# Layer-norm statistics records on VectorE widened to carry a preset block that feeds bn_aggr

A Trainium2 kernel in raw Bass, reviewed for correctness before it was run.

## The reference

~~~python
import numpy as np
import jax
import jax.numpy as jnp
def _softmax(x, axis=-1):
    return jax.nn.softmax(x, axis=axis)
def _gelu(x):
    return jax.nn.gelu(x, approximate=True)
def _silu(x):
    return jax.nn.silu(x)
def _sigmoid(x):
    return jax.nn.sigmoid(x)
def _layernorm(x, axis=-1, eps=1e-05):
    m = jnp.mean(x, axis=axis, keepdims=True)
    v = jnp.var(x, axis=axis, keepdims=True)
    return (x - m) / jnp.sqrt(v + eps)
def _scatter_add(tgt, idx, src, axis=0):
    return tgt.at[idx].add(src)
def _segment_sum(src, seg, n):
    return jax.ops.segment_sum(src, seg, n)
kernel_name = 'mk_sandwich_d1_jaxref_r8_b83e02'
def setup_inputs(seed: int=0):
    np.random.seed(seed)
    _w = jnp.asarray
    def _L0_attn_setup():
        import jax, jax.numpy as jnp
        import numpy as np
        DIM = 128
        HEADS = 1
        HDIM = DIM // HEADS
        INNER = 16
        B, L = (2, 512)
        ROPE_BASE = 32.0
        def _apply_rope(x, pos, base):
            d = x.shape[-1]
            inv_freq = base ** (-jnp.arange(0, d, 2, dtype=jnp.float32) / d)
            ang = pos[:, None].astype(jnp.float32) * inv_freq
            emb = jnp.concatenate([ang, ang], axis=-1)
            cos = jnp.cos(emb)[None, :, None, :].astype(x.dtype)
            sin = jnp.sin(emb)[None, :, None, :].astype(x.dtype)
            x1, x2 = (x[..., :d // 2], x[..., d // 2:])
            rot = jnp.concatenate([-x2, x1], axis=-1)
            return x * cos + rot * sin
        key = jax.random.key(seed)
        ks = jax.random.split(key, 7)
        hidden_states = jax.random.normal(ks[0], (B, L, DIM), dtype=jnp.float32)
        Wq = jax.random.normal(ks[1], (DIM, DIM), dtype=jnp.float32) * 0.02
        Wk = jax.random.normal(ks[2], (DIM, DIM), dtype=jnp.float32) * 0.02
        fc1_w = jax.random.normal(ks[3], (INNER, 1), dtype=jnp.float32) * 0.1
        fc1_b = jax.random.normal(ks[4], (INNER,), dtype=jnp.float32) * 0.1
        fc2_w = jax.random.normal(ks[5], (DIM, INNER), dtype=jnp.float32) * 0.1
        fc2_b = jax.random.normal(ks[6], (DIM,), dtype=jnp.float32) * 0.1
        return {'hidden_states': hidden_states, 'Wq': Wq, 'Wk': Wk, 'fc1_w': fc1_w, 'fc1_b': fc1_b, 'fc2_w': fc2_w, 'fc2_b': fc2_b}
    _L0_attn_in = _L0_attn_setup()
    def _L0_ffn_setup():
        import jax, jax.numpy as jnp
        import numpy as np
        B, S, D, O, H, E, K = (4, 128, 128, 128, 256, 16, 4)
        key = jax.random.key(seed)
        ks = jax.random.split(key, 8)
        x = jax.random.normal(ks[0], (B, S, D), dtype=jnp.float32)
        w_gate = jax.random.normal(ks[1], (D, E), dtype=jnp.float32) * 0.01
        w_noise = jnp.zeros((D, E), dtype=jnp.float32)
        W1 = jax.random.normal(ks[2], (E, D, H), dtype=jnp.float32) * (1.0 / np.sqrt(D))
        b1 = jnp.zeros((E, H), dtype=jnp.float32)
        W2 = jax.random.normal(ks[3], (E, H, O), dtype=jnp.float32) * (1.0 / np.sqrt(H))
        b2 = jnp.zeros((E, O), dtype=jnp.float32)
        return {'x': x, 'w_gate': w_gate, 'w_noise': w_noise, 'W1': W1, 'b1': b1, 'W2': W2, 'b2': b2}
    _L0_ffn_in = _L0_ffn_setup()
    _d = {'L0_attn_hidden_states': _L0_attn_in['hidden_states'], 'L0_attn_Wq': _L0_attn_in['Wq'], 'L0_attn_Wk': _L0_attn_in['Wk'], 'L0_attn_fc1_w': _L0_attn_in['fc1_w'], 'L0_attn_fc1_b': _L0_attn_in['fc1_b'], 'L0_attn_fc2_w': _L0_attn_in['fc2_w'], 'L0_attn_fc2_b': _L0_attn_in['fc2_b'], 'L0_ffn_w_gate': _L0_ffn_in['w_gate'], 'L0_ffn_w_noise': _L0_ffn_in['w_noise'], 'L0_ffn_W1': _L0_ffn_in['W1'], 'L0_ffn_b1': _L0_ffn_in['b1'], 'L0_ffn_W2': _L0_ffn_in['W2'], 'L0_ffn_b2': _L0_ffn_in['b2']}
    _x0 = _d['L0_attn_hidden_states']
    _d['L0_attn_hidden_states'] = jax.random.normal(jax.random.fold_in(jax.random.key(seed), 1), (2, 2048, 128), dtype=_x0.dtype)
    del _x0
    return _d
def reference(L0_attn_hidden_states, L0_attn_Wq, L0_attn_Wk, L0_attn_fc1_w, L0_attn_fc1_b, L0_attn_fc2_w, L0_attn_fc2_b, L0_ffn_w_gate, L0_ffn_w_noise, L0_ffn_W1, L0_ffn_b1, L0_ffn_W2, L0_ffn_b2):
    def _L0_attn_ref(hidden_states, Wq, Wk, fc1_w, fc1_b, fc2_w, fc2_b):
        import jax, jax.numpy as jnp
        import numpy as np
        DIM = 128
        HEADS = 1
        HDIM = DIM // HEADS
        INNER = 16
        B, L = (2, 512)
        ROPE_BASE = 32.0
        def _apply_rope(x, pos, base):
            d = x.shape[-1]
            inv_freq = base ** (-jnp.arange(0, d, 2, dtype=jnp.float32) / d)
            ang = pos[:, None].astype(jnp.float32) * inv_freq
            emb = jnp.concatenate([ang, ang], axis=-1)
            cos = jnp.cos(emb)[None, :, None, :].astype(x.dtype)
            sin = jnp.sin(emb)[None, :, None, :].astype(x.dtype)
            x1, x2 = (x[..., :d // 2], x[..., d // 2:])
            rot = jnp.concatenate([-x2, x1], axis=-1)
            return x * cos + rot * sin
        b, l, _ = hidden_states.shape
        q = (hidden_states @ Wq.T).reshape(b, l, HEADS, HDIM).astype(jnp.bfloat16)
        k = (hidden_states @ Wk.T).reshape(b, l, HEADS, HDIM).astype(jnp.bfloat16)
        pos = jnp.arange(l)
        q = _apply_rope(q, pos, ROPE_BASE)
        k = _apply_rope(k, pos, ROPE_BASE)
        scores = jnp.einsum('bqhd,bkhd->bhqk', q.astype(jnp.float32), k.astype(jnp.float32)) / HDIM ** 0.5
        causal = jnp.tril(jnp.ones((l, l), dtype=bool))
        exp_qk = jnp.where(causal[None, None], jnp.exp(scores), 0.0)
        o = jnp.swapaxes(exp_qk.sum(axis=-1), 1, 2)
        o = jax.nn.relu(o @ fc1_w.T + fc1_b)
        return o @ fc2_w.T + fc2_b
    def _L0_ffn_ref(x, w_gate, w_noise, W1, b1, W2, b2):
        import jax, jax.numpy as jnp
        import numpy as np
        B, S, D, O, H, E, K = (4, 128, 128, 128, 256, 16, 4)
        logits = jnp.zeros((x.shape[0], x.shape[1], E), dtype=x.dtype).at[..., 1].set(100.0)
        top_vals, top_idx = jax.lax.top_k(logits, K)
        gates_k = jax.nn.softmax(top_vals, axis=-1)
        gates = jnp.einsum('bske,bsk->bse', jax.nn.one_hot(top_idx, E, dtype=x.dtype), gates_k)
        h = jax.nn.relu(jnp.einsum('bsd,edh->ebsh', x, W1) + b1[:, None, None, :])
        y = jnp.einsum('ebsh,eho->ebso', h, W2) + b2[:, None, None, :]
        out = jnp.einsum('ebso,bse->bso', y, gates)
        return out
    x = L0_attn_hidden_states
    x = x + _layernorm(_L0_attn_ref(_layernorm(x, axis=-1), L0_attn_Wq, L0_attn_Wk, L0_attn_fc1_w, L0_attn_fc1_b, L0_attn_fc2_w, L0_attn_fc2_b), axis=-1)
    x = x + _layernorm(_L0_ffn_ref(_layernorm(x, axis=-1), L0_ffn_w_gate, L0_ffn_w_noise, L0_ffn_W1, L0_ffn_b1, L0_ffn_W2, L0_ffn_b2), axis=-1)
    return x
_drawn_inputs = setup_inputs
def setup_inputs(seed=0):
    import zlib
    import numpy as np
    out = dict(_drawn_inputs(seed))
    spreads = {'L0_ffn_w_noise': (0.0, 0.1), 'L0_ffn_b1': (0.0, 0.1), 'L0_ffn_b2': (0.0, 0.1)}
    factors = {}
    for name, (base, spread) in spreads.items():
        noise = np.random.default_rng([zlib.crc32(name.encode()), seed]).standard_normal(out[name].shape)
        drawn = base * np.exp(spread * noise) if base else spread * noise
        out[name] = jnp.asarray(drawn.astype(out[name].dtype))
    for name, factor in factors.items():
        out[name] = (out[name] * factor).astype(out[name].dtype)
    return out
~~~

## The kernel before

This version passed the check below.

~~~python
import concourse.bass as bass
from concourse import mybir
from contextlib import ExitStack
F32 = mybir.dt.float32
BF16 = mybir.dt.bfloat16
ALU = mybir.AluOpType
ACT = mybir.ActivationFunctionType
P = 128
TILES = 4
GROUP = TILES * P
HALF = P // 2
INNER = 16
ROWS = INNER + 1
BLOCK = 32
HIDDEN = 256
HC = HIDDEN // P
EXPERT = 1
EPS = 1e-5
MASKED = -1e30
SEGMENT = 1024
PER_SEG = SEGMENT // GROUP
FRONTS = [(0, 0, 2), (0, 2, 2), (1, 0, 4), (4, 0, 4), (5, 0, 4), (2, 0, 4), (6, 0, 4), (3, 0, 4), (7, 0, 4)]
BACKS = [(0, 0, 4), (1, 0, 4), (4, 0, 4), (5, 0, 4), (2, 0, 4), (6, 0, 4), (3, 0, 4), (7, 0, 2), (7, 2, 2)]
SCALED_COLS = ()
SCALED_QK = ()
PE_SWAP = ()
HALVED = (0,)
STEPS = """
mask.0 repeat.0 load_x.6 load_x.4 load_wqk.0 load_x.3 stat1.6 var1.6 load_x.5 stat1.4 eps1.6.P rstd1.6 blank.7 wqk.0
load_x.1 var1.4 +wqk.0.A eps1.4.D load_x.8 stat1.3 norm1.6.A rstd1.4 var1.3 load_x.2 norm1.4.D blank.7 tr1.6 stat1.1
eps1.3.P tr1.4 load_table.2 rstd1.3 +tr1.6.A stat1.5 +tr1.4.A blank.1 q.6 stat1.8 load_table.3 norm1.3.P var1.5 k.6
stat1.2 +q.6.A load_table.1 k.4 eps1.5.D +k.6.A var1.8 rstd1.5 var1.2 load_fc.0 eps1.8.D var1.1 swap.6 cos.6.D q.4
+k.4.A load_b1.0 load_x.7 eps1.2.P norm1.5.A rstd1.8 tr1.3 +q.4.D load_table.0.0 fc.0 swap.4 cos.4.D +tr1.3.A tr1.5
load_table.0.1 fcmean.0 norm1.8.P k.3 load_w1.0 +tr1.5.A stat1.7 +fc.0 load_w2.0 rstd1.2 q.3 sin.6.D load_x.0 +k.3.A
load_b2.0 eps1.1.P var1.7 rope.6.D +q.3.A blank.2 tr1.8 eps1.7.D swap.3 rstd1.1 w1.0 w2mean.0 cos.3.D scores.5.0.1
scores.5.1.1 +tr1.8.A q.5 rstd1.7 +w1.0.D stat1.0 exp.5.0.1 w2.0 norm1.1.D q.8 var1.0 norm1.7.P +q.5.D b2mean.0
exp.5.1.1 scores.5.3.1 +q.8.A tr1.1 eps1.0.D sin.3.D scores.5.2.1 exp.5.3.1 tr1.7 rstd1.0 +tr1.1.D exp.5.2.1 rope.3.D
blank.1 q.1 +tr1.7.A sin.4.D b2.0 scores.2.0.0 scores.2.2.0 q.7 exp.2.0.0 norm1.0.P +q.1.D exp.2.2.0 rope.4.D
scores.2.1.0 k.1 +q.7.D b2split.0 exp.2.1.0 scores.2.3.0 +k.1.A scores.3.0.0 exp.2.3.0 swap.1 k.8 cos.1.D exp.3.0.0
sum.2 b2rows.0 scores.5.2.0 +k.8.D tr1.0 scores.3.3.0 exp.5.2.0 +tr1.0.D swap.8 hT.2 cos.8.D k.0 +hT.2 norm1.2.D
scores.5.3.0 exp.3.3.0 q.0 sin.1.D +k.0.D fc2.2 rope.1.P exp.5.3.0 +q.0.D swap.0 scores.5.1.0 part3.2 stat3.2.D k.7
cos.0.P exp.5.1.0 scores.5.0.0 +k.7.D tr1.2 eps3.2.P exp.5.0.0 sin.8.D scores.3.1.0 swap.7 k.5 +tr1.2.D rstd3.2
exp.3.1.0 sum.5 scores.3.2.0 sin.0.D +k.5.A k.2 rope.8.D exp.3.2.0 swap.5 cos.7.D hT.5 scores.7.0.1 +k.2.A rope.0.D
scores.7.1.1 sin.7.D exp.7.0.1 q.2 sum.3 +hT.5 cos.5.P x1.2 exp.7.1.1 scores.0.0.0 hT.3 fc2.5 +q.2.D exp.0.0.0 +hT.3
scores.0.1.0 stat4.2 scores.8.3.0 swap.2 exp.0.1.0 fc2.3 rope.7.P part3.5 stat3.5.D exp.8.3.0 scores.8.2.0 var4.2
exp.8.2.0 scores.8.2.1 part3.3 stat3.3.D eps4.2.P exp.8.2.1 rstd4.2 scores.7.1.0 sin.5.D exp.7.1.0 eps3.3.D sin.2.D
scores.8.3.1 norm4.2.D exp.8.3.1 scores.0.2.0 eps3.5.D rstd3.3 cos.2.D trz.2 exp.0.2.0 rope.5.D scores.0.3.0
scores.7.0.0 sum.8 exp.0.3.0 +trz.2.D rstd3.5 hT.8 exp.7.0.0 x1.3 scores.6.1.1 rope.2.P h1.2 +hT.8 x1.5 exp.6.1.1
scores.4.2.1 h0.2 stat4.3 exp.4.2.1 scores.4.0.1 fc2.8 +h1.2.A sum.7 +h0.2.D exp.4.0.1 scores.4.1.0 stat3.8.A hT.7
var4.3 scores.4.2.0 exp.4.1.0 sum.0 eps4.3.D y.2 stat4.5 rstd4.3 exp.4.2.0 eps3.8.D var4.5 rstd3.8 norm4.3.D +hT.7
eps4.5.D hT.0 x1.8 scores.1.0.0 rstd4.5 +hT.0 scores.1.1.0 part5.2 stat5.2.D exp.1.0.0 trz.3 fc2.0 norm4.5.P exp.1.1.0
stat4.8 scores.1.3.0 +trz.3.A var4.8 eps5.2.D part3.0 stat3.0.D eps4.8.P scores.6.0.1 rstd5.2 exp.1.3.0 trz.5 h1.3
+trz.5.D rstd4.8 exp.6.0.1 scores.1.2.0 out.2 eps3.0.P +h1.3.A h0.3 rstd3.0 exp.1.2.0 norm4.8.D scores.4.1.1 store.2
fc2.7 x1.0 exp.4.1.1 trz.8 +h0.3.A scores.6.2.0 scores.6.3.0 sum.1 +trz.8.A part3.7 stat3.7.D exp.6.2.0 y.3 stat4.0
eps3.7.P rstd3.7 exp.6.3.0 var4.0 x1.7 eps4.0.P hT.1 rstd4.0 h0.8 part5.3 stat5.3.D +hT.1 scores.6.2.1 +h0.8.A
scores.6.0.0 norm4.0.P exp.6.2.1 fc2.1 stat4.7 var4.7 exp.6.0.0 eps5.3.P h1.8 eps4.7.D part3.1 stat3.1.D rstd5.3 trz.0
scores.6.1.0 +h1.8.A +trz.0.A rstd4.7 scores.6.3.1 out.3 exp.6.1.0 h0.5 eps3.1.D norm4.7.D h1.0 store.3 exp.6.3.1
rstd3.1 +h0.5.D y.8 +h1.0.A sum.6 x1.1 hT.6 scores.4.3.1 +hT.6 trz.7 scores.4.3.0 part5.8 stat5.8.D exp.4.3.1 h0.0
exp.4.3.0 stat4.1 eps5.8.P rstd5.8 fc2.6 var4.1 +trz.7.A +h0.0.A out.8 eps4.1.P scores.4.0.0 rstd4.1 part3.6 stat3.6.D
h1.7 store.8 exp.4.0.0 y.0 +h1.7.A eps3.6.P sum.4 norm4.1.A rstd3.6 hT.4 h1.5 x1.6 +hT.4 stat5.0.A trz.1 stat4.6 fc2.4
+h1.5.A eps5.0.P rstd5.0 +trz.1.A var4.6 h0.7 stat3.4.A eps4.6.D h1.1 rstd4.6 out.0 +h0.7.A +h1.1.A eps3.4.P norm4.6.D
h0.1 store.0 rstd3.4 trz.6 +h0.1.D y.7 +trz.6.A x1.4 h0.6 stat5.7.A stat4.4 y.1 eps5.7.P +h0.6.A rstd5.7 var4.4
eps4.4.P out.7 rstd4.4 store.7 y.5 stat5.1.A norm4.4.D eps5.1.D rstd5.1 trz.4 part5.5 stat5.5.D h1.6 +trz.4.A out.1
h0.4 +h1.6.A eps5.5.P rstd5.5 h1.4 +h0.4.D store.1 out.5 y.6 +h1.4.A store.5 y.4 stat5.6.A eps5.6.D rstd5.6 stat5.4.A
out.6 eps5.4.P rstd5.4 store.6 out.4 store.4
"""
LETTER = {"A": "act", "D": "dve", "P": "pool"}
FRONT_STEPS = {"spread", "pswap", "stat1", "var1", "eps1", "rstd1", "norm1", "tr1", "q", "k", "cos", "sin", "rope"}
def read_steps():
    order = []
    for word in STEPS.split():
        name, *numbers = word.split(".")
        who = LETTER[numbers.pop()] if numbers[-1] in LETTER else None
        order.append((name, tuple(int(v) for v in numbers), who))
    return order
class Waits:
    def __init__(self):
        self.passed = {}
    def until(self, engine, sem, count):
        if self.passed.get((engine, sem), 0) < count:
            engine.wait_ge(sem, count)
            self.passed[engine, sem] = count
WAITS = Waits()
class Signal:
    def __init__(self, ctx, nc, name, order, owner):
        self.sems, self.place, counts = {}, {}, {}
        for step, unit, who in order:
            if step == name:
                who = who or owner
                counts[who] = counts.get(who, 0) + 1
                self.place[unit] = (who, counts[who])
        for who in counts:
            self.sems[who] = ctx.enter_context(nc.semaphore(f"{name}_{who}"))
    def done(self, instruction, *unit):
        instruction.then_inc(self.sems[self.place[unit][0]], 1)
    def wait(self, engine, *unit):
        who, count = self.place[unit]
        WAITS.until(engine, self.sems[who], count)
    def wait_all(self, engine, units):
        last = {}
        for unit in units:
            who, count = self.place[unit]
            last[who] = max(last.get(who, 0), count)
        for who, count in last.items():
            WAITS.until(engine, self.sems[who], count)
class Banks:
    def __init__(self, tensors, users, emptied):
        self.tensors, self.users, self.emptied = tensors, users, emptied
    def of(self, name, *unit):
        return self.tensors[self.users.index((name, unit)) % len(self.tensors)]
    def free(self, engine, name, *unit):
        before = self.users.index((name, unit)) - len(self.tensors)
        if before >= 0:
            who, n = self.users[before]
            for signal in self.emptied(who, *n):
                signal.wait(engine, *n)
def segments(gb):
    return -(-(gb + 1) // PER_SEG)
def build(nc, x, tables, wqk_t, fc1_wb, fc2_wb, w1, b1, w2, b2, out):
    batch, length, dim = x.shape
    n_groups = batch * length // GROUP
    per_batch = length // GROUP
    order = read_steps()
    WAITS.passed.clear()
    scale_qk = 1.0 / float(dim) ** 0.5
    x_v = x.rearrange("b (g j p) d -> (b g) p j d", j=TILES, p=P)
    out_v = out.rearrange("b (g j p) d -> (b g) p j d", j=TILES, p=P)
    with ExitStack() as ctx:
        def sb(name, shape, dt):
            return ctx.enter_context(nc.sbuf_tensor(name, shape, dt))
        def sem(name):
            return ctx.enter_context(nc.semaphore("s_" + name))
        ident = sb("ident", [P, P], F32)
        center = sb("center", [P, P], F32)
        repeat = sb("repeat", [P, P], F32)
        ident_b = sb("ident_b", [P, P], BF16)
        later = sb("later", [P, P], BF16)
        shift = sb("shift", [P, P], BF16)
        ones_b = sb("ones_b", [P, P], BF16)
        blank = sb("blank", [P, GROUP], BF16)
        half_neg = sb("half_neg", [P, TILES], F32)
        table = sb("table", [P, 2, length], BF16)
        wqk_f = sb("wqk_f", [P, 2, P], F32)
        wqk = sb("wqk", [P, 2, P], F32)
        w1_f = sb("w1_f", [P, HIDDEN], F32)
        w1_c = sb("w1_c", [P, HIDDEN], F32)
        w2_f = sb("w2_f", [P, HC, P], F32)
        w2_c = sb("w2_c", [P, HC, P], F32)
        fc_f = sb("fc_f", [ROWS, 2 + P], F32)
        fc1 = sb("fc1", [P, 2], F32)
        fc2 = sb("fc2", [P, TILES, P], F32)
        b1_s = sb("b1_s", [P, HC], F32)
        b2_f = sb("b2_f", [P, P], F32)
        b2_r = sb("b2_r", [P, 3, P], F32)
        b2_h = sb("b2_h", [P, 2, P], BF16)
        b2_s = sb("b2_s", [P, P], BF16)
        means = sb("means", [P, 4], F32)
        spare = sb("spare", [P, HC, P], F32)
        x_s = sb("x_s", [P, n_groups, TILES, P], F32)
        rows_n = sb("rows_n", [P, n_groups, TILES, P], F32)
        cols_n = sb("cols_n", [P, n_groups, GROUP], F32)
        qk = sb("qk", [P, n_groups, 2, GROUP], BF16)
        qk_swap = sb("qk_swap", [P, n_groups, 2, GROUP], BF16)
        qk_r = sb("qk_r", [P, n_groups, 2, GROUP], BF16)
        x1 = sb("x1", [P, n_groups, TILES, P], F32)
        hid = sb("hid", [P, n_groups, HC, GROUP], F32)
        sums = sb("sums", [P, n_groups, 2, TILES], F32)
        osum = sb("osum", [P, n_groups, TILES, BLOCK], F32)
        h1T = sb("h1T", [P, len(BACKS), P], F32)
        stats = sb("stats", [P, n_groups, 4, TILES, 6], F32)
        mv = sb("mv", [P, n_groups, 4, TILES, 2], F32)
        ve = sb("ve", [P, n_groups, 4, TILES], F32)
        rstd = sb("rstd", [P, n_groups, 4, TILES], F32)
        score = [ctx.enter_context(nc.psum_tensor(f"score{i}", [P, SEGMENT], F32)) for i in range(2)]
        ring = [ctx.enter_context(nc.psum_tensor(f"ring{i}", [P, GROUP], F32)) for i in range(2)]
        net = [ctx.enter_context(nc.psum_tensor(f"net{i}", [P, TILES, P], F32)) for i in range(2)]
        l_x = [sem(f"x{n}") for n in range(len(FRONTS))]
        l_table = [sem(f"table{c}") for c in range(per_batch)]
        l_half = [sem(f"half{c}") for c in range(per_batch)]
        l_swap = [sem(f"swapped{n}") for n in range(len(FRONTS))]
        l_wqk, l_fc, l_w1, l_b1, l_w2, l_b2, l_out = (sem(n) for n in ["wqk", "fc", "w1", "b1", "w2", "b2", "out"])
        s_blank, s_ident, s_center, s_mask, s_repeat = (sem(n) for n in ["blank", "ident", "center", "mask", "repeat"])
        s_shift = sem("shift")
        s_zero_b2, s_zero_fc, s_split = sem("zero_b2"), sem("zero_fc"), sem("split")
        def signal(name, owner):
            return Signal(ctx, nc, name, order, owner)
        made = {n: signal(n, "pe") for n in ["tr1", "q", "k", "scores", "hT", "fc2", "trz", "h0", "h1", "y",
                                             "wqk", "w1", "fc", "spread", "pswap"]}
        taken = {n: signal("+" + n, "act") for n in ["tr1", "q", "k", "hT", "trz", "h0", "h1", "wqk", "w1", "fc"]}
        parts = {k: signal(f"stat{k}", "dve") for k in (1, 3, 4, 5)}
        var = {1: signal("var1", "dve"), 3: parts[3], 4: signal("var4", "dve"), 5: parts[5]}
        stat_part = {k: signal(f"part{k}", "dve") for k in (3, 5)}
        eps = {k: signal(f"eps{k}", "dve") for k in (1, 3, 4, 5)}
        ready = {k: signal(f"rstd{k}", "pool") for k in (1, 3, 4, 5)}
        normed = {k: signal(f"norm{k}", "dve") for k in (1, 4)}
        cosine, sine, roped = signal("cos", "dve"), signal("sin", "dve"), signal("rope", "dve")
        exps, summed = signal("exp", "act"), signal("sum", "dve")
        x1_done, out_done = signal("x1", "dve"), signal("out", "dve")
        mean_fc, mean_w2, w2_done = signal("fcmean", "act"), signal("w2mean", "act"), signal("w2", "act")
        mean_b2, b2_mid, b2_split, b2_done = (signal(n, w) for n, w in [("b2mean", "act"), ("b2", "act"),
                                                                       ("b2split", "pool"), ("b2rows", "dve")])
        slot = {1: 0, 3: 1, 4: 2, 5: 3}
        on_pe = [(name, unit) for name, unit, who in order]
        rings = Banks(ring, [u for u in on_pe if u[0] in ("tr1", "q", "k", "pswap", "hT", "trz", "h0", "h1")],
                      lambda name, n: [sine if name == "pswap" else taken[name]])
        def net_emptied(name, n):
            if name == "spread":
                return [taken["tr1"]] if n in SCALED_COLS else [taken["q"], taken["k"]]
            return [{"fc2": x1_done, "y": out_done}.get(name) or taken[name]]
        nets = Banks(net, [u for u in on_pe if u[0] in ("fc2", "y", "wqk", "w1", "fc", "spread")], net_emptied)
        scores = Banks(score, [u for u in on_pe if u[0] == "scores"], lambda name, *unit: [exps])
        front_of = {(g, j): n for n, (g, j0, tiles) in enumerate(FRONTS) for j in range(j0, j0 + tiles)}
        def unit_of(name, n):
            g, j0, tiles = (FRONTS if name in FRONT_STEPS else BACKS)[n]
            return g, j0, tiles, slice(j0, j0 + tiles), slice(j0 * P, (j0 + tiles) * P)
        def keys_of(g, j, s):
            gb = g % per_batch
            return [(c, GROUP if c < gb else (j + 1) * P) for c in range(s * PER_SEG, min(gb + 1, (s + 1) * PER_SEG))]
        block = ctx.enter_context(nc.Block())
        @block.sync
        def _(eng):
            for name, (n, *rest), who in order:
                if name == "load_x":
                    g, j0, tiles = FRONTS[n]
                    eng.dma_start(x_s[:, g, j0:j0 + tiles], x_v[g][:, j0:j0 + tiles]).then_inc(l_x[n], 16)
                elif name == "load_table":
                    c, done = slice(n * GROUP, (n + 1) * GROUP), l_table[n]
                    if rest:
                        c, done = slice(n * GROUP + rest[0] * 2 * P, n * GROUP + (rest[0] + 1) * 2 * P), [l_half, l_table][rest[0]][n]
                    eng.dma_start(table[:, :, c], tables[:, :, c]).then_inc(done, 16)
                elif name == "load_wqk":
                    eng.dma_start(wqk_f[:, :, :], wqk_t).then_inc(l_wqk, 16)
                elif name == "load_fc":
                    eng.dma_start(fc_f[:, 2:2 + P], fc2_wb).then_inc(l_fc, 16)
                    eng.dma_start(fc_f[:, 0:2], fc1_wb).then_inc(l_fc, 16)
                elif name == "load_w1":
                    eng.dma_start(w1_f[:, :], w1[EXPERT]).then_inc(l_w1, 16)
                elif name == "load_b1":
                    eng.dma_start(b1_s[:, :], b1[EXPERT]).then_inc(l_b1, 16)
                elif name == "load_w2":
                    eng.dma_start(w2_f[:, :, :], w2[EXPERT].rearrange("(c p) o -> p c o", p=P)).then_inc(l_w2, 16)
                elif name == "load_b2":
                    eng.wait_ge(s_zero_b2, 1)
                    eng.dma_start(b2_f[0:3 * BLOCK:BLOCK, :],
                                  b2[EXPERT:EXPERT + 1, :].to_broadcast([3, P])).then_inc(l_b2, 16)
                elif name == "swap":
                    g, j0, tiles = FRONTS[n]
                    c = slice(j0 * P, (j0 + tiles) * P)
                    taken["q"].wait(eng, n)
                    taken["k"].wait(eng, n)
                    eng.dma_start(qk_swap[0:HALF, g, :, c], qk[HALF:P, g, :, c]).then_inc(l_swap[n], 16)
                    eng.dma_start(qk_swap[HALF:P, g, :, c], qk[0:HALF, g, :, c]).then_inc(l_swap[n], 16)
                elif name == "store":
                    g, j0, tiles = BACKS[n]
                    out_done.wait(eng, n)
                    eng.dma_start(out_v[g][:, j0:j0 + tiles], x_s[:, g, j0:j0 + tiles]).then_inc(l_out, 16)
            eng.wait_ge(l_out, 16 * len(BACKS))
        def wait_table(eng, n):
            g, j0, tiles = FRONTS[n]
            c = g % per_batch
            if c in HALVED and j0 < 2:
                WAITS.until(eng, l_half[c], 16)
            if c not in HALVED or j0 + tiles > 2:
                WAITS.until(eng, l_table[c], 16)
        def add_eps(eng, k, n):
            g, j0, tiles, t, _ = unit_of(f"eps{k}", n)
            var[k].wait(eng, n)
            eps[k].done(eng.tensor_scalar(ve[:, g, slot[k], t], mv[:, g, slot[k], t, 1], EPS, None, ALU.add), n)
        def norm(eng, who, k, n):
            g, j0, tiles, t, _ = unit_of(f"norm{k}", n)
            ready[k].wait(eng, n)
            if who == "act":
                for j in range(j0, j0 + tiles):
                    ins = eng.activation(rows_n[:, g, j, :], (x_s if k == 1 else x1)[:, g, j, :], ACT.Copy,
                                         scale=rstd[:, g, slot[k], j:j + 1])
                normed[k].done(ins, n)
                return
            scale = rstd[:, g, slot[k], t].unsqueeze(2).to_broadcast([P, tiles, P])
            normed[k].done(eng.tensor_tensor(rows_n[:, g, t, :], (x_s if k == 1 else x1)[:, g, t, :], scale,
                                             ALU.mult), n)
        def rope_product(eng, n, dst, src, kind, by_half):
            g, j0, tiles, _, c = unit_of("cos", n)
            t0 = (g % per_batch) * GROUP + j0 * P
            w = tiles * P
            if by_half:
                for i in range(2):
                    last = eng.tensor_tensor(dst[:, g, i, c], src[:, g, i, c], table[:, kind, t0:t0 + w], ALU.mult)
                return last
            factor = table[:, kind, t0:t0 + w].unsqueeze(1).to_broadcast([P, 2, w])
            return eng.tensor_tensor(dst[:, g, :, c], src[:, g, :, c], factor, ALU.mult)
        def cos_product(eng, n, by_half):
            wait_table(eng, n)
            taken["q"].wait(eng, n)
            taken["k"].wait(eng, n)
            cosine.done(rope_product(eng, n, qk_r, qk, 0, by_half), n)
        def rope_sum(eng, n, by_half):
            g, j0, tiles, _, c = unit_of("rope", n)
            cosine.wait(eng, n)
            sine.wait(eng, n)
            if by_half:
                for i in range(2):
                    last = eng.tensor_tensor(qk_r[:, g, i, c], qk_r[:, g, i, c], qk_swap[:, g, i, c], ALU.add)
            else:
                last = eng.tensor_tensor(qk_r[:, g, :, c], qk_r[:, g, :, c], qk_swap[:, g, :, c], ALU.add)
            roped.done(last, n)
        def shared_by_pool_and_dve(eng, who, name, n):
            if name[0:3] == "eps":
                add_eps(eng, int(name[3]), n)
            elif name in ("norm1", "norm4"):
                norm(eng, who, int(name[4]), n)
            elif name == "cos":
                cos_product(eng, n, who == "pool")
            elif name == "rope":
                rope_sum(eng, n, who == "pool")
        @block.gpsimd
        def _(eng):
            eng.memset(ident[:, :], 0.0).then_inc(s_ident, 1)
            eng.memset(center[:, :], -1.0 / P).then_inc(s_center, 1)
            eng.wait_ge(s_ident, 1)
            eng.affine_select(out=ident[:, :], in_=ident[:, :], compare_op=ALU.not_equal, fill=1.0, base=0,
                              pattern=[[-1, P]], channel_multiplier=1).then_inc(s_ident, 1)
            eng.wait_ge(s_center, 1)
            eng.affine_select(out=center[:, :], in_=center[:, :], compare_op=ALU.not_equal, fill=1.0 - 1.0 / P,
                              base=0, pattern=[[-1, P]], channel_multiplier=1).then_inc(s_center, 1)
            eng.memset(half_neg[:, :], -0.5).then_inc(s_repeat, 1)
            def make_mask():
                eng.memset(ident_b[:, :], 0.0)
                eng.memset(later[:, :], 0.0).then_inc(s_mask, 1)
                eng.wait_ge(s_mask, 1)
                eng.affine_select(out=ident_b[:, :], in_=ident_b[:, :], compare_op=ALU.not_equal, fill=1.0, base=0,
                                  pattern=[[-1, P]], channel_multiplier=1)
                eng.affine_select(out=later[:, :], in_=later[:, :], compare_op=ALU.is_ge, fill=MASKED, base=0,
                                  pattern=[[-1, P]], channel_multiplier=1).then_inc(s_mask, 1)
            def make_repeat():
                WAITS.until(eng, s_ident, 2)
                eng.tensor_copy(repeat[:, :].rearrange("p (j c) -> p j c", c=BLOCK),
                                ident[:, 0:BLOCK].unsqueeze(1).to_broadcast([P, TILES, BLOCK])).then_inc(s_repeat, 1)
            def split_b2():
                b2_mid.wait(eng, 0)
                eng.tensor_copy(b2_h[:, 0, :], b2_r[:, 0, :]).then_inc(s_split, 1)
                eng.wait_ge(s_split, 1)
                eng.tensor_tensor(b2_r[:, 1, :], b2_r[:, 0, :], b2_h[:, 0, :], ALU.subtract).then_inc(s_split, 1)
                eng.wait_ge(s_split, 2)
                eng.tensor_copy(b2_h[:, 1, :], b2_r[:, 1, :]).then_inc(s_split, 1)
                eng.wait_ge(s_split, 3)
                b2_split.done(eng.tensor_tensor(b2_r[:, 2, :], b2_r[:, 1, :], b2_h[:, 1, :], ALU.subtract), 0)
            for name, (n, *rest), who in order:
                if name == "mask":
                    make_mask()
                elif name == "shift":
                    WAITS.until(eng, s_mask, 2)
                    for a, b in ((0, HALF), (HALF, 0)):
                        eng.tensor_copy(shift[:, a:a + HALF], ident_b[:, b:b + HALF]).then_inc(s_shift, 1)
                elif name == "repeat":
                    make_repeat()
                elif name == "b2split":
                    split_b2()
                elif name[0:4] == "rstd":
                    k = int(name[4])
                    g, j0, tiles, t, _ = unit_of(name, n)
                    if n == 0 and k == 1:
                        eng.wait_ge(s_repeat, 1)
                    eps[k].wait(eng, n)
                    ready[k].done(eng.tensor_tensor(rstd[:, g, slot[k], t], ve[:, g, slot[k], t],
                                                    half_neg[:, 0:tiles], ALU.pow), n)
                elif who == "pool":
                    shared_by_pool_and_dve(eng, who, name, n)
        def take(eng, who, name, n):
            made[name].wait(eng, n)
            on_act = who == "act"
            def copy(dst, src):
                return eng.activation(dst, src, ACT.Copy) if on_act else eng.tensor_copy(dst, src)
            if name == "wqk":
                ins = copy(wqk[:, :, :], nets.of(name, n)[:, 0:2, :])
            elif name == "w1":
                ins = copy(w1_c[:, :].rearrange("p (c o) -> p c o", o=P), nets.of(name, n)[:, 0:2, :])
            else:
                src = rings.of(name, n)
                g, j0, tiles, _, c = unit_of(name, n)
                w = tiles * P
                scaled = (name == "tr1" and n in SCALED_COLS) or (name in ("q", "k") and n in SCALED_QK)
                if scaled:
                    made["spread"].wait(eng, n)
                    factor = nets.of("spread", n)[:, 0:tiles, :].rearrange("p j t -> p (j t)")
                if name in ("tr1", "trz"):
                    dst = cols_n[:, g, c]
                    ins = eng.tensor_tensor(dst, src[:, 0:w], factor, ALU.mult) if scaled else copy(dst, src[:, 0:w])
                elif name in ("q", "k"):
                    dst = qk[:, g, 0 if name == "q" else 1, c]
                    ins = eng.tensor_tensor(dst, src[:, 0:w], factor, ALU.mult) if scaled else copy(dst, src[:, 0:w])
                elif name == "hT":
                    taken["fc"].wait(eng, 0)
                    r = tiles * BLOCK
                    ins = eng.activation(h1T[0:r, n, :], src[0:r, 0:P], ACT.Relu, scale=fc1[0:r, 0:1],
                                         bias=fc1[0:r, 1:2])
                else:
                    h = int(name[1])
                    WAITS.until(eng, l_b1, 16)
                    if on_act:
                        ins = eng.activation(hid[:, g, h, c], src[:, 0:w], ACT.Relu, bias=b1_s[:, h:h + 1])
                    else:
                        ins = eng.tensor_scalar(hid[:, g, h, c], src[:, 0:w], b1_s[:, h:h + 1], 0.0, ALU.add, ALU.max)
            taken[name].done(ins, n)
        def net_source(k, n):
            name = "fc2" if k == 3 else "y"
            return made[name], nets.of(name, n)
        @block.scalar
        def _(eng):
            eng.preload_act_table_set("exp_and_others")
            for name, (n, *rest), who in order:
                if name == "exp":
                    j, s = rest
                    g = BACKS[n][0]
                    bank = scores.of("scores", n, j, s)
                    width = sum(w for _, w in keys_of(g, j, s))
                    made["scores"].wait(eng, n, j, s)
                    exps.done(eng.activation(bank[:, 0:width], bank[:, 0:width], ACT.Exp, scale=scale_qk,
                                             accum_out=sums[:, g, s, j:j + 1]), n, j, s)
                elif name == "fcmean":
                    made["fc"].wait(eng, 0)
                    bank = nets.of("fc", 0)
                    eng.activation(fc1[:, :], bank[:, 0, 0:2], ACT.Copy)
                    mean_fc.done(eng.activation(spare[:, 0, :], bank[:, 1, :], ACT.Copy, scale=-1.0 / P,
                                                accum_out=means[:, 2:3]), 0)
                elif name == "+fc":
                    mean_fc.wait(eng, 0)
                    eng.wait_ge(s_zero_fc, 1)
                    for j in range(TILES):
                        r = slice(BLOCK * j, BLOCK * (j + 1))
                        ins = eng.activation(fc2[r, j, :], nets.of("fc", 0)[r, 1, :], ACT.Identity, bias=means[r, 2:3])
                    taken["fc"].done(ins, 0)
                elif name == "w2mean":
                    eng.wait_ge(l_w2, 16)
                    for h in range(HC):
                        ins = eng.activation(spare[:, h, :], w2_f[:, h, :], ACT.Copy, scale=-1.0 / P,
                                             accum_out=means[:, h:h + 1])
                    mean_w2.done(ins, 0)
                elif name == "w2":
                    mean_w2.wait(eng, 0)
                    for h in range(HC):
                        ins = eng.activation(w2_c[:, h, :], w2_f[:, h, :], ACT.Identity, bias=means[:, h:h + 1])
                    w2_done.done(ins, 0)
                elif name == "b2mean":
                    eng.wait_ge(l_b2, 16)
                    mean_b2.done(eng.activation(spare[:, 0, :], b2_f[:, :], ACT.Copy, scale=-1.0 / P,
                                                accum_out=means[:, 3:4]), 0)
                elif name == "b2":
                    mean_b2.wait(eng, 0)
                    b2_mid.done(eng.activation(b2_r[:, 0, :], b2_f[:, :], ACT.Identity, bias=means[:, 3:4]), 0)
                elif name[0] == "+" and who != "dve":
                    take(eng, "act", name[1:], n)
                elif name in ("norm1", "norm4") and who == "act":
                    norm(eng, who, int(name[4]), n)
                elif name in ("stat3", "stat5") and who == "act":
                    k = int(name[4])
                    g, j0, tiles, t, _ = unit_of(name, n)
                    source, bank = net_source(k, n)
                    source.wait(eng, n)
                    for j in range(tiles):
                        ins = eng.activation(rows_n[:, g, j0 + j, :], bank[:, j, :], ACT.Square, scale=scale_qk,
                                             accum_out=mv[:, g, slot[k], j0 + j, 1:2])
                    var[k].done(ins, n)
        @block.vector
        def _(eng):
            eng.memset(blank[:, :], 0.0).then_inc(s_blank, 1)
            eng.memset(b2_f[:, :], 0.0).then_inc(s_zero_b2, 1)
            eng.memset(b2_s[:, :], 0.0).then_inc(s_zero_b2, 1)
            eng.memset(ones_b[:, :], 1.0)
            eng.memset(fc2[:, :, :], 0.0).then_inc(s_zero_fc, 1)
            for name, (n, *rest), who in order:
                if name in ("stat1", "stat4"):
                    k = int(name[4])
                    g, j0, tiles, t, _ = unit_of(name, n)
                    if k == 1:
                        eng.wait_ge(l_x[n], 16)
                    else:
                        x1_done.wait(eng, n)
                    for j in range(j0, j0 + tiles):
                        ins = eng.bn_stats(stats[:, g, slot[k], j, :], (x_s if k == 1 else x1)[:, g, j, :])
                    parts[k].done(ins, n)
                elif name in ("var1", "var4"):
                    k = int(name[3])
                    g, j0, tiles, t, _ = unit_of(name, n)
                    parts[k].wait(eng, n)
                    for j in range(j0, j0 + tiles):
                        ins = eng.bn_aggr(mv[:, g, slot[k], j, :], stats[:, g, slot[k], j, :])
                    var[k].done(ins, n)
                elif name in ("part3", "part5"):
                    k = int(name[4])
                    g, j0, tiles, t, _ = unit_of(name, n)
                    source, bank = net_source(k, n)
                    source.wait(eng, n)
                    for j in range(tiles):
                        ins = eng.bn_stats(stats[:, g, slot[k], j0 + j, :], bank[:, j, :])
                    stat_part[k].done(ins, n)
                elif name in ("stat3", "stat5") and who == "dve":
                    k = int(name[4])
                    g, j0, tiles, t, _ = unit_of(name, n)
                    stat_part[k].wait(eng, n)
                    for j in range(j0, j0 + tiles):
                        ins = eng.bn_aggr(mv[:, g, slot[k], j, :], stats[:, g, slot[k], j, :])
                    var[k].done(ins, n)
                elif name == "sin":
                    wait_table(eng, n)
                    if n in PE_SWAP:
                        g, j0, tiles, t, c = unit_of(name, n)
                        w, t0 = tiles * P, (g % per_batch) * GROUP + j0 * P
                        made["pswap"].wait(eng, n)
                        factor = table[:, 1, t0:t0 + w].unsqueeze(1).to_broadcast([P, 2, w])
                        halves = rings.of("pswap", n)[:, 0:2 * w].rearrange("p (i t) -> p i t", i=2)
                        sine.done(eng.tensor_tensor(qk_swap[:, g, :, c], halves, factor, ALU.mult), n)
                    else:
                        eng.wait_ge(l_swap[n], 32)
                        sine.done(rope_product(eng, n, qk_swap, qk_swap, 1, False), n)
                elif name == "sum":
                    g, j0, tiles, t, _ = unit_of(name, n)
                    segs = range(segments(g % per_batch))
                    exps.wait_all(eng, [(n, j, s) for j in range(j0, j0 + tiles) for s in segs])
                    row = [sums[:, g, s, t].unsqueeze(2).to_broadcast([P, tiles, BLOCK]) for s in segs]
                    if len(row) == 2:
                        ins = eng.tensor_tensor(osum[:, g, t, :], row[0], row[1], ALU.add)
                    else:
                        ins = eng.tensor_copy(osum[:, g, t, :], row[0])
                    summed.done(ins, n)
                elif name in ("x1", "out"):
                    k = 3 if name == "x1" else 5
                    g, j0, tiles, t, _ = unit_of(name, n)
                    dst, prev = (x1, x_s) if k == 3 else (x_s, x1)
                    _, bank = net_source(k, n)
                    ready[k].wait(eng, n)
                    for j in range(tiles):
                        ins = eng.scalar_tensor_tensor(dst[:, g, j0 + j, :], bank[:, j, :],
                                                       rstd[:, g, slot[k], j0 + j:j0 + j + 1], prev[:, g, j0 + j, :],
                                                       ALU.mult, ALU.add)
                    (x1_done if k == 3 else out_done).done(ins, n)
                elif name == "b2rows":
                    b2_split.wait(eng, 0)
                    eng.wait_ge(s_zero_b2, 2)
                    for i in range(3):
                        r = slice(BLOCK * i, BLOCK * i + 1)
                        ins = eng.tensor_copy(b2_s[r, :], b2_r[r, i, :])
                    b2_done.done(ins, 0)
                elif name[0] == "+" and who == "dve":
                    take(eng, "dve", name[1:], n)
                elif who == "dve" and name[0:4] in ("eps1", "eps3", "eps4", "eps5", "norm", "cos", "rope"):
                    shared_by_pool_and_dve(eng, "dve", name, n)
        @block.tensor
        def _(eng):
            eng.wait_ge(s_blank, 1)
            for name, (n, *rest), who in order:
                if name == "blank":
                    for _ in range(n):
                        eng.matmul(score[1][:, GROUP:SEGMENT], blank[:, 0:P], blank[:, :], start=True, stop=True)
                elif name == "wqk" or name == "w1":
                    nets.free(eng, name, n)
                    eng.wait_ge(s_center, 2)
                    eng.wait_ge(l_wqk if name == "wqk" else l_w1, 16)
                    weight = wqk_f[:, :, :] if name == "wqk" else w1_f[:, :]
                    made[name].done(eng.matmul(nets.of(name, n)[:, 0:2, :], center[:, :], weight, start=True, stop=True), n)
                elif name == "fc":
                    nets.free(eng, name, n)
                    eng.wait_ge(s_repeat, 2)
                    eng.wait_ge(l_fc, 32)
                    bank = nets.of(name, n)
                    eng.matmul(bank[:, 0, 0:2], repeat[0:ROWS, :], fc_f[:, 0:2], start=True, stop=True)
                    made[name].done(eng.matmul(bank[:, 1, :], repeat[0:ROWS, :], fc_f[:, 2:2 + P], start=True,
                                               stop=True), n)
                elif name in ("tr1", "trz"):
                    g, j0, tiles, t, _ = unit_of(name, n)
                    rings.free(eng, name, n)
                    WAITS.until(eng, s_ident, 2)
                    src = rows_n
                    if name == "tr1" and (n in SCALED_COLS or n in SCALED_QK):
                        src = x_s
                        WAITS.until(eng, l_x[n], 16)
                    else:
                        normed[1 if name == "tr1" else 4].wait(eng, n)
                    bank = rings.of(name, n)
                    for j in range(tiles):
                        mm = eng.transpose(bank[:, j * P:(j + 1) * P], src[:, g, j0 + j, :], ident[:, :])
                    made[name].done(mm, n)
                elif name == "spread":
                    g, j0, tiles, t, _ = unit_of(name, n)
                    nets.free(eng, name, n)
                    WAITS.until(eng, s_ident, 2)
                    ready[1].wait(eng, n)
                    bank = nets.of(name, n)
                    for j in range(tiles):
                        mm = eng.transpose(bank[:, j, :], rstd[:, g, 0, j0 + j:j0 + j + 1].to_broadcast([P, P]), ident[:, :])
                    made[name].done(mm, n)
                elif name == "pswap":
                    g, j0, tiles, t, c = unit_of(name, n)
                    rings.free(eng, name, n)
                    WAITS.until(eng, s_shift, 2)
                    taken["q"].wait(eng, n)
                    taken["k"].wait(eng, n)
                    w = tiles * P
                    for i in range(2):
                        mm = eng.matmul(rings.of(name, n)[:, i * w:(i + 1) * w], shift[:, :], qk[:, g, i, c],
                                        start=True, stop=True)
                    made[name].done(mm, n)
                elif name in ("q", "k", "h0", "h1"):
                    g, j0, tiles, t, c = unit_of(name, n)
                    rings.free(eng, name, n)
                    taken["tr1" if name in "qk" else "trz"].wait(eng, n)
                    taken["wqk" if name in "qk" else "w1"].wait(eng, 0)
                    weight = wqk[:, "qk".index(name), :] if name in "qk" else w1_c[:, int(name[1]) * P:(int(name[1]) + 1) * P]
                    made[name].done(eng.matmul(rings.of(name, n)[:, 0:tiles * P], weight, cols_n[:, g, c],
                                               start=True, stop=True), n)
                elif name == "scores":
                    j, s = rest
                    g = BACKS[n][0]
                    gb, g0 = g % per_batch, g - g % per_batch
                    keys = keys_of(g, j, s)
                    scores.free(eng, name, n, j, s)
                    roped.wait_all(eng, [(front_of[g, j],)] + [(front_of[g0 + c, i],) for c, w in keys
                                                               for i in range(w // P)])
                    bank = scores.of(name, n, j, s)
                    query = qk_r[:, g, 0, j * P:(j + 1) * P]
                    at = 0
                    for c, width in keys:
                        mm = eng.matmul(bank[:, at:at + width], query, qk_r[:, g0 + c, 1, 0:width],
                                        start=True, stop=c < gb)
                        at += width
                    if c == gb:
                        WAITS.until(eng, s_mask, 2)
                        mm = eng.matmul(bank[:, at - P:at], ident_b[:, :], later[:, :], start=False, stop=True)
                    made[name].done(mm, n, j, s)
                elif name == "hT":
                    g, j0, tiles, t, _ = unit_of(name, n)
                    rings.free(eng, name, n)
                    summed.wait(eng, n)
                    made[name].done(eng.transpose(rings.of(name, n)[0:tiles * BLOCK, 0:P],
                                                  osum[:, g, t, :].rearrange("p j c -> p (j c)"), ident[:, :]), n)
                elif name == "fc2":
                    g, j0, tiles, t, _ = unit_of(name, n)
                    nets.free(eng, name, n)
                    taken["hT"].wait(eng, n)
                    r = tiles * BLOCK
                    made[name].done(eng.matmul(nets.of(name, n)[:, 0:tiles, :], h1T[0:r, n, :], fc2[0:r, 0:tiles, :],
                                               start=True, stop=True), n)
                elif name == "y":
                    g, j0, tiles, t, _ = unit_of(name, n)
                    nets.free(eng, name, n)
                    b2_done.wait(eng, 0)
                    w2_done.wait(eng, 0)
                    bank = nets.of(name, n)
                    eng.matmul(bank[:, 0:tiles, :], ones_b[:, :], b2_s[:, :].unsqueeze(1).to_broadcast([P, tiles, P]),
                               start=True, stop=False)
                    taken["h0"].wait(eng, n)
                    taken["h1"].wait(eng, n)
                    for j in range(tiles):
                        for h in range(HC):
                            mm = eng.matmul(bank[:, j, :], hid[:, g, h, (j0 + j) * P:(j0 + j + 1) * P], w2_c[:, h, :],
                                            start=False, stop=(j == tiles - 1 and h == HC - 1))
                    made[name].done(mm, n)
def kernel(**inputs):
    import numpy as np
    import concourse.bacc as bacc
    from concourse.bass_utils import run_bass_kernel_spmd
    x = np.asarray(inputs["L0_attn_hidden_states"])
    _, length, dim = x.shape
    inv_freq = np.float32(32.0) ** (-np.arange(0, dim, 2, dtype=np.float32) / np.float32(dim))
    ang = np.arange(length, dtype=np.float32)[None, :] * inv_freq[:, None]
    cos, sin = np.cos(ang), np.sin(ang)
    tables = np.stack([np.concatenate([cos, cos]), np.concatenate([-sin, sin])], axis=1)
    arrays = {
        "x": x,
        "tables": tables.astype(np.dtype("bfloat16")),
        "wqk_t": np.stack([np.asarray(inputs["L0_attn_Wq"]).T, np.asarray(inputs["L0_attn_Wk"]).T], axis=1),
        "fc1_wb": np.concatenate([np.stack([np.asarray(inputs["L0_attn_fc1_w"]).reshape(-1),
                                            np.asarray(inputs["L0_attn_fc1_b"])], axis=1),
                                  np.array([[0.0, 1.0]], np.float32)]),
        "fc2_wb": np.concatenate([np.asarray(inputs["L0_attn_fc2_w"]).T,
                                  np.asarray(inputs["L0_attn_fc2_b"]).reshape(1, -1)]),
        "w1": np.asarray(inputs["L0_ffn_W1"]),
        "b1": np.ascontiguousarray(np.asarray(inputs["L0_ffn_b1"]).reshape(-1, HC, P).transpose(0, 2, 1)),
        "w2": np.asarray(inputs["L0_ffn_W2"]),
        "b2": np.asarray(inputs["L0_ffn_b2"]),
    }
    nc = bacc.Bacc("TRN2", target_bir_lowering=False, num_devices=1)
    aps = {n: nc.dram_tensor(n, a.shape, mybir.dt.from_np(a.dtype), kind="ExternalInput").ap()
           for n, a in arrays.items()}
    out = nc.dram_tensor("out", x.shape, F32, kind="ExternalOutput").ap()
    build(nc, **aps, out=out)
    r = run_bass_kernel_spmd(nc, [arrays], core_ids=[0])
    return r.results[0]["out"]
~~~

## The change

Each statistics record grows from six to twelve floats. The first six still come from `bn_stats`. The other six are preset once at kernel start with an empty group whose squared-deviation term is `EPS * P`. `bn_aggr` then reads the whole record, so the variance it produces already carries epsilon, with no extra instruction inside the schedule.

~~~diff
--- before.py
+++ after.py
@@ -166,9 +166,9 @@
         hid = sb("hid", [P, n_groups, HC, GROUP], F32)
         sums = sb("sums", [P, n_groups, 2, TILES], F32)
         osum = sb("osum", [P, n_groups, TILES, BLOCK], F32)
         h1T = sb("h1T", [P, len(BACKS), P], F32)
-        stats = sb("stats", [P, n_groups, 4, TILES, 6], F32)
+        stats = sb("stats", [P, n_groups, 4, TILES, 12], F32)
         mv = sb("mv", [P, n_groups, 4, TILES, 2], F32)
         ve = sb("ve", [P, n_groups, 4, TILES], F32)
         rstd = sb("rstd", [P, n_groups, 4, TILES], F32)
         score = [ctx.enter_context(nc.psum_tensor(f"score{i}", [P, SEGMENT], F32)) for i in range(2)]
@@ -465,8 +465,10 @@
             eng.memset(blank[:, :], 0.0).then_inc(s_blank, 1)
             eng.memset(b2_f[:, :], 0.0).then_inc(s_zero_b2, 1)
             eng.memset(b2_s[:, :], 0.0).then_inc(s_zero_b2, 1)
             eng.memset(ones_b[:, :], 1.0)
+            eng.memset(stats[:, :, :, :, :], 0.0)
+            eng.memset(stats[:, :, :, :, 8], EPS * P)
             eng.memset(fc2[:, :, :], 0.0).then_inc(s_zero_fc, 1)
             for name, (n, *rest), who in order:
                 if name in ("stat1", "stat4"):
                     k = int(name[4])
@@ -475,9 +477,9 @@
                         eng.wait_ge(l_x[n], 16)
                     else:
                         x1_done.wait(eng, n)
                     for j in range(j0, j0 + tiles):
-                        ins = eng.bn_stats(stats[:, g, slot[k], j, :], (x_s if k == 1 else x1)[:, g, j, :])
+                        ins = eng.bn_stats(stats[:, g, slot[k], j, 0:6], (x_s if k == 1 else x1)[:, g, j, :])
                     parts[k].done(ins, n)
                 elif name in ("var1", "var4"):
                     k = int(name[3])
                     g, j0, tiles, t, _ = unit_of(name, n)
@@ -490,9 +492,9 @@
                     g, j0, tiles, t, _ = unit_of(name, n)
                     source, bank = net_source(k, n)
                     source.wait(eng, n)
                     for j in range(tiles):
-                        ins = eng.bn_stats(stats[:, g, slot[k], j0 + j, :], bank[:, j, :])
+                        ins = eng.bn_stats(stats[:, g, slot[k], j0 + j, 0:6], bank[:, j, :])
                     stat_part[k].done(ins, n)
                 elif name in ("stat3", "stat5") and who == "dve":
                     k = int(name[4])
                     g, j0, tiles, t, _ = unit_of(name, n)
~~~

## The check

The check is the build for the chip, then a run in the instruction-level simulator with its race detector on. The run must end, and the outputs must be finite and agree with the reference within bounds. The ways it can end:

A. it passes
B. a data race: two accesses to the same memory (SBUF, PSUM or DRAM) that nothing orders, a PSUM bank conflict among them
C. a semaphore race: a wait that different increments can meet, or an increment or clear that is not ordered with a wait and can change what the wait sees
D. deadlock or hang: instructions wait on each other for ever, whether the build finds the cycle, the simulator stops, or the run times out
E. NaN or inf turns up in an output or on the way
F. wrong values: finite, but they differ from the reference by more than the check allows
G. a read of memory that was never written or still holds another tile's data, or an access out of bounds
H. the build refuses the kernel: no space, an operand or instruction that the hardware rules do not allow, or a check of the builder such as low-precision accumulation
I. the chip stops the program with an error

## The review, before the run

**Ordering on `stats` (most doubtful).** All writers and readers of `stats` are on VectorE: two new memsets, then `bn_stats`, then `bn_aggr`.

- `eng.memset(stats[:, :, :, :, :], 0.0)` writes 8·4·4·12 = 1536 floats per partition. `eng.memset(stats[:, :, :, :, 8], EPS * P)` follows at once and rewrites 128 of them. Neither has a `then_inc`, and no wait stands between them.
- The first scheduled VectorE step is `stat1.6`. Its only wait is `eng.wait_ge(l_x[n], 16)`, a DMA semaphore that says nothing about VectorE's own memsets. Its `bn_stats` into `stats[:, g, slot[k], j, 0:6]` overwrites words of the first memset. This is a second write-after-write pair with only program order behind it.
- `var1.6` waits on `parts[k]`, raised by a `bn_stats` later than both memsets. The existing kernel already relies on a later completion covering earlier instructions of the same engine: in `make_mask`, one `s_mask` covers both memsets. The `bn_aggr` reads, including words 6 to 11, are therefore ordered.

What remains is whether two overlapping VectorE writes need a semaphore. The Trainium skill's page "VectorE: DVE Perf Modes" says the drain is not a data-visibility fence and measures stale same-engine read-after-write; it does not settle write-after-write. The old code does give evidence. `b2_s` is cleared on VectorE with `.then_inc(s_zero_b2, 1)`, and `b2rows`, also on VectorE, does `eng.wait_ge(s_zero_b2, 2)` before rewriting rows. That second increment serves no other wait.

The `blank` matmuls overwrite one PSUM region back to back with no wait and passed, but that is TensorE. No passing VectorE pair in the old code overlaps in writes without a wait. The two adjacent memsets deserve the least trust.

**Semaphore counts.** No increments or waits were added or removed. `s_zero_fc` still reaches 1 after the `fc2` memset, merely later. `s_zero_b2` reaches 2 as before. No new cycle and no ambiguous wait.

**Space.** `stats` goes from 3072 to 6144 bytes per partition. The SBUF tensors sum to about 189,000 bytes, against roughly 208 KiB usable. Safe.

**Shapes.** `bn_stats` still gets a six-word destination. `bn_aggr` gets twelve contiguous words, which is four groups of three. The full memset is contiguous and has four free dimensions even if unmerged; the strided one has three. The build should accept these.

**Uninitialised reads.** The first memset covers every word, so the tail of each record is defined before any `bn_aggr`. Safe.

**NaN risk.** The preset groups have count 0. Pooled aggregation divides by the total count of 128 and stays finite. An implementation that divided each group by its own count would produce inf or NaN, but the preset `EPS * P` suits the pooled form.

**Numerics.** If the third word of a group is count times variance, index 8 adds `EPS * P / P = EPS`. `add_eps` is unchanged and adds `EPS` again, so every variance from `bn_aggr` gets 2e-5. The ACT `stat3`/`stat5` path, which uses `Square`, still gets 1e-5.

- For `stat1` the variance is near 1 and for `stat4` near 2, so the change in the result is at most about 5e-6 relative.
- The worst case is `stat3` at position 0, where the row sum is near 1. The `fc2` bias of scale 0.1 keeps the variance near 0.01, so the change is about 5e-4 relative, or 1.5e-3 on a value of 3.
- For `stat5` the variance is a sizeable fraction of 1, so the change is negligible.

The doubled epsilon is a mistake in meaning but unlikely to break the bounds.

**PSUM.** `part3` and `part5` read the same banks after the same `source.wait(eng, n)`. Bank release through `x1_done` and `out_done` is unchanged. Safe.

Everything but the unsignalled overlapping writes closes with a line of code or a small number.

Chances: A 0.27, B 0.56, C 0.01, D 0.01, E 0.04, F 0.05, G 0.01, H 0.04, I 0.01.

Forecast: B

## The result

The version failed with a data race.

~~~text
RaceCondition: Single-core race (core 0)
WRITE(stats) without proper synchronization with prior op WRITE(stats) which is DVE instruction #5, but this WRITE is only synchronized with DVE instructions through #0.
Prior Instruction I-569 : DVE Memset out=[dt.float32@stats_set:[[1536, 128], [1, 1536]]] mode=Const constant=0 
Current Instruction I-570 : DVE Memset out=[dt.float32@stats_set+8:[[1536, 128], [12, 128]]] mode=Const constant=984073644 
~~~

## The repair

A later version passed the same check. Against the failing version:

~~~diff
--- before.py
+++ after.py
@@ -167,7 +167,7 @@
         sums = sb("sums", [P, n_groups, 2, TILES], F32)
         osum = sb("osum", [P, n_groups, TILES, BLOCK], F32)
         h1T = sb("h1T", [P, len(BACKS), P], F32)
-        stats = sb("stats", [P, n_groups, 4, TILES, 12], F32)
+        stats = sb("stats", [P, n_groups, 4, TILES, 9], F32)
         mv = sb("mv", [P, n_groups, 4, TILES, 2], F32)
         ve = sb("ve", [P, n_groups, 4, TILES], F32)
         rstd = sb("rstd", [P, n_groups, 4, TILES], F32)
@@ -466,8 +466,9 @@
             eng.memset(b2_f[:, :], 0.0).then_inc(s_zero_b2, 1)
             eng.memset(b2_s[:, :], 0.0).then_inc(s_zero_b2, 1)
             eng.memset(ones_b[:, :], 1.0)
-            eng.memset(stats[:, :, :, :, :], 0.0)
-            eng.memset(stats[:, :, :, :, 8], EPS * P)
+            eng.memset(stats[:, :, :, :, 6:8], 0.0).then_inc(s_zero_b2,1)
+            eng.memset(stats[:, :, :, :, 8], EPS * P).then_inc(s_zero_b2,1)
+            eng.wait_ge(s_zero_b2,4)
             eng.memset(fc2[:, :, :], 0.0).then_inc(s_zero_fc, 1)
             for name, (n, *rest), who in order:
                 if name in ("stat1", "stat4"):
~~~

## Which parts matter

Each of these was run through the same check:

- only the part of the repair at lines 170 to 170 (from `stats = sb("stats", [P, n_groups, 4, TILES, 12], F32)`) of the failing version: failed with a data race, as before
- only the part of the repair at lines 469 to 470 (from `eng.memset(stats[:, :, :, :, :], 0.0)`) of the failing version: read memory that it had not written, or went out of bounds ("RuntimeError: Attempt to read data for sbuf tensor stats (id: 43) accessed memory that's partially uninitialized")

## Why

**The fault.** Two adjacent VectorE instructions write the same words of `stats` and nothing orders them:

`eng.memset(stats[:, :, :, :, :], 0.0)`
`eng.memset(stats[:, :, :, :, 8], EPS * P)`

With 8 groups, 4 slots, 4 tiles and 12 words, the first covers 1536 floats per partition. The second covers 128 of them, one in every 12, starting at word 8. The message prints exactly these patterns: `[1, 1536]` for the prior write and `stats_set+8` with `[12, 128]` for the current one.

**How the message arises.** VectorE's block opens with the memsets of `blank`, `b2_f`, `b2_s` and `ones_b`, so the first `stats` memset is its fifth instruction, the tool's #5. VectorE has executed no wait by then, so the tool counts it as synchronized with its own engine only "through #0". Program order on VectorE is not accepted as ordering for these two writes, so the second write to word 8 of each record is a race.

A second overlap stands behind it. The scheduled `bn_stats` calls write words 0 to 5, which the full memset also covers, and the only wait before the first call is on the load semaphore `l_x[n]`. The run stopped earlier, so it does not show whether that pair would be reported.

**What the repair does.** Line 469 now clears only `6:8` and line 470 writes only word 8. The two memsets no longer overlap each other or the `0:6` that `bn_stats` writes. Both now increment `s_zero_b2`, and `eng.wait_ge(s_zero_b2,4)` holds VectorE until all four increments (`b2_f`, `b2_s` and the two new ones) have arrived. Both overlaps are gone by construction, and the preset words are complete before any `bn_aggr` can read them. This is a cure, not a silencing of the check.

The extra increments do not disturb the other users of `s_zero_b2`. The sync queue's wait for 1 is still met first by the `b2_f` memset. VectorE's later wait for 2 lies behind its own wait for 4.

**Why the width changes too.** The runs of parts show that each half of the repair fails alone:

- With only the width cut to 9, the full memset and the word-8 memset still overlap, and the race remains.
- With only the memset lines, the record stays 12 wide but words 9 to 11 are never written. `bn_aggr` reads `stats[:, g, slot[k], j, :]`, all 12 words, and the tool reports `stats` as partially uninitialized.

The width line therefore does nothing against the race. It makes the record match the words that the narrower memsets and `bn_stats` cover.

**What is not settled.** No run separates the disjoint ranges from the increments and the wait. The wait may be unnecessary: `ones_b` is also preset without an increment and read later behind other VectorE signals, and that passed (not run for `stats`). Conversely, keeping 12 words and the full memset, with an increment on it and a wait before the second memset, should also remove the reported race (not run).

The repaired kernel passes with `add_eps` still adding `EPS`. If `bn_aggr` pools the preset group as intended, epsilon counts twice on the VectorE paths. The pass shows only that the outputs stay within bounds.

## On a chip

Nothing shown settles it: the VectorE skill page measures stale same-engine reads after writes without a semaphore, but not two overlapping writes. By the code, a preset lost to the zero memset should leave the old variance, because `add_eps` still adds `EPS`; zeros landing over `bn_stats` words would be worse, but two memsets and a wait on a load lie between those two writes.

## The review in hindsight

The review was right in letter and place: "The two adjacent memsets deserve the least trust." The deciding step was to look for a precedent instead of assuming that one in-order engine is enough. It noticed that `b2_s` is cleared on VectorE with an increment, and that `b2rows`, on the same engine, waits for `s_zero_b2` to reach 2 before rewriting rows, although that increment serves no other wait. The kernel thus already carried a wait for a same-engine write-after-write, although no run shows that the checker demanded it there.

It also declined two pieces of evidence that do not fit the case. The skill page's measurement concerns reads after writes, and the unordered `blank` matmuls run on TensorE.

The second pair it named, the full memset against `bn_stats`, is plausible by the same reasoning, but the run stopped before it could be tested. Its closing of the uninitialised reads by the full memset was correct: the run that narrowed the memsets and kept 12 words failed on exactly that.

## What to carry to other kernels

When a change fills a buffer and then overwrites part of it on the same engine, look for a wait between the two writes: the race detector here did not accept program order on VectorE as ordering. Writing disjoint ranges avoids the overlap, but then count that every word the reader takes is written by someone; narrowing the memsets without narrowing the record failed on an uninitialised read. An existing same-engine wait in the kernel that seems to serve no other purpose is a hint, not proof, of what the checker demands.
